# Setup-phase staging of weights and first-group activations: deeper weight slots, separate buffers laid over later tensors, and a new split of the permute work

A Trainium2 kernel in raw Bass, reviewed for correctness before it was run.

## The reference

~~~python
import numpy as np
import jax
import jax.numpy as jnp
def _softmax(x, axis=-1):
    return jax.nn.softmax(x, axis=axis)
def _gelu(x):
    return jax.nn.gelu(x, approximate=True)
def _silu(x):
    return jax.nn.silu(x)
def _sigmoid(x):
    return jax.nn.sigmoid(x)
def _layernorm(x, axis=-1, eps=1e-05):
    m = jnp.mean(x, axis=axis, keepdims=True)
    v = jnp.var(x, axis=axis, keepdims=True)
    return (x - m) / jnp.sqrt(v + eps)
def _scatter_add(tgt, idx, src, axis=0):
    return tgt.at[idx].add(src)
def _segment_sum(src, seg, n):
    return jax.ops.segment_sum(src, seg, n)
kernel_name = 'mk_adaln_ffn_d1_seqx_r8_fa4d2c'
def setup_inputs(seed: int=0):
    np.random.seed(seed)
    _w = jnp.asarray
    def _rec_inputs():
        import jax
        import jax.numpy as jnp
        _rk = jax.random.key(seed)
        x = -0.000125 + 0.9999 * jax.random.normal(jax.random.fold_in(_rk, 1), (128, 32, 512), jnp.float32)
        _lenS = 32 - jax.random.randint(jax.random.fold_in(_rk, 7), (128,), 0, max(1, 32 // 4) + 1, jnp.int32)
        _lenS2 = 32 - jax.random.randint(jax.random.fold_in(_rk, 8), (128,), 0, max(1, 32 // 4) + 1, jnp.int32)
        cond_128 = 0.0061147 + 1.02565 * jax.random.normal(jax.random.fold_in(_rk, 11), (128, 128), jnp.float32)
        fside_S_0 = -0.022604 + 0.987366 * jax.random.normal(jax.random.fold_in(_rk, 12), (32,), jnp.float32)
        return (x, cond_128, fside_S_0)
    x, cond_128, fside_S_0 = _rec_inputs()
    def _L0_cond_setup():
        import jax, jax.numpy as jnp
        import numpy as np
        from jax import lax
        N, C_IN, L = (32, 32, 512)
        C_OUT, K, GROUPS = (32, 9, 4)
        C_DIM, PAD, STRIDE = (128, 4, 1)
        key = jax.random.key(seed)
        k1, k2, k3, k4, k5 = jax.random.split(key, 5)
        x = jax.random.normal(k1, (N, C_IN, L), dtype=jnp.float32)
        c = jax.random.normal(k2, (N, C_DIM), dtype=jnp.float32)
        weight = jax.random.normal(k3, (C_OUT, C_IN // GROUPS, K), dtype=jnp.float32)
        c_weight = jax.random.normal(k4, (C_OUT, C_DIM), dtype=jnp.float32)
        bias = jax.random.normal(k5, (C_OUT,), dtype=jnp.float32)
        return {'x': x, 'c': c, 'weight': weight, 'c_weight': c_weight, 'bias': bias}
    _L0_cond_all = _L0_cond_setup()
    _L0_cond_in = {k: v for k, v in _L0_cond_all.items() if k in ('weight', 'c_weight')}
    del _L0_cond_all
    def _L0_ffn_setup():
        import jax, jax.numpy as jnp
        import numpy as np
        D = 512
        F = 1376
        B, S = (4, 256)
        key = jax.random.key(seed)
        k_x, k_g, k_u, k_d = jax.random.split(key, 4)
        scale = 0.02
        return {'x': jax.random.normal(k_x, (B, S, D), dtype=jnp.float32), 'W_gate': jax.random.normal(k_g, (F, D), dtype=jnp.float32) * scale, 'W_up': jax.random.normal(k_u, (F, D), dtype=jnp.float32) * scale, 'W_down': jax.random.normal(k_d, (D, F), dtype=jnp.float32) * scale}
    _L0_ffn_all = _L0_ffn_setup()
    _L0_ffn_in = {k: v for k, v in _L0_ffn_all.items() if k in ('W_gate', 'W_up', 'W_down')}
    del _L0_ffn_all
    return {'x': x, 'cond_128': cond_128, 'fside_S_0': fside_S_0, 'L0_cond_weight': _L0_cond_in['weight'], 'L0_cond_c_weight': _L0_cond_in['c_weight'], 'L0_ffn_W_gate': _L0_ffn_in['W_gate'], 'L0_ffn_W_up': _L0_ffn_in['W_up'], 'L0_ffn_W_down': _L0_ffn_in['W_down']}
def reference(x, cond_128, fside_S_0, L0_cond_weight, L0_cond_c_weight, L0_ffn_W_gate, L0_ffn_W_up, L0_ffn_W_down):
    import jax
    import jax.numpy as jnp
    def _L0_cond_ref(x, c, weight, c_weight, bias):
        import jax, jax.numpy as jnp
        import numpy as np
        from jax import lax
        N, C_IN, L = (32, 32, 512)
        C_OUT, K, GROUPS = (32, 9, 4)
        C_DIM, PAD, STRIDE = (128, 4, 1)
        out = lax.conv_general_dilated(x, weight, window_strides=(STRIDE,), padding=[(PAD, PAD)], dimension_numbers=('NCH', 'OIH', 'NCH'), feature_group_count=GROUPS)
        ctx = jnp.einsum('nd,od->no', c, c_weight)
        out = out + ctx[:, :, None] + bias[None, :, None]
        return out
    def _L0_ffn_ref(x, W_gate, W_up, W_down):
        import jax, jax.numpy as jnp
        import numpy as np
        D = 512
        F = 1376
        B, S = (4, 256)
        out_shape = x.shape[:-1] + (W_down.shape[0],)
        xt = x.reshape(-1, x.shape[-1])
        up = xt @ W_up.T
        gate = jax.nn.silu(xt @ W_gate.T)
        y = gate * up @ W_down.T
        return y.reshape(out_shape)
    x = x + _L0_ffn_ref(_L0_cond_ref(x, cond_128, L0_cond_weight, L0_cond_c_weight, fside_S_0), L0_ffn_W_gate, L0_ffn_W_up, L0_ffn_W_down)
    return x
_drawn_inputs = setup_inputs
def setup_inputs(seed=0):
    import zlib
    import numpy as np
    out = dict(_drawn_inputs(seed))
    spreads = {}
    factors = {}
    for name, (base, spread) in spreads.items():
        noise = np.random.default_rng([zlib.crc32(name.encode()), seed]).standard_normal(out[name].shape)
        drawn = base * np.exp(spread * noise) if base else spread * noise
        out[name] = jnp.asarray(drawn.astype(out[name].dtype))
    for name, factor in factors.items():
        out[name] = (out[name] * factor).astype(out[name].dtype)
    return out
~~~

## The kernel before

This version passed the check below.

~~~python
from contextlib import ExitStack
import concourse.bass as bass
from concourse import mybir
F32 = mybir.dt.float32
F32R = mybir.dt.float32r
BF16 = mybir.dt.bfloat16
ALU = mybir.AluOpType
ACT = mybir.ActivationFunctionType
P = 128
def adaln_ffn(nc, x, cond, bias, conv_w, ctx_w, w_gate, w_up, w_down, out):
    N, CH, L = x.shape
    _, CG, TAPS = conv_w.shape
    F = w_gate.shape[0]
    G = CH // CG
    PAD = TAPS // 2
    R = P // CG
    KC = L // P
    JJ = P // R
    WB = 4
    STEPS = L // R // WB
    TOK = WB * P
    OB = TOK // N
    FC = -(-F // P)
    HEAD_P = R - PAD
    HEAD0 = HEAD_P * CG
    HALO = TAPS - 1
    QN = HALO + R
    TB0 = (R - HALO) * CG
    ROW = L + PAD
    assert N == P and CG == 8 and R == 16 and KC == 4 and QN % 2 == 0 and CH * CG * TAPS == conv_w.shape[0] * conv_w.shape[1] * conv_w.shape[2]
    def width(fc):
        return min(P, F - fc * P)
    GU_LOADS = -(-FC // 2)
    LOADS = 2 * GU_LOADS + KC
    GU_UNITS = 2 * FC
    D_PARTS = -(-FC // 4)
    UNITS = GU_UNITS + KC * D_PARTS
    UNITS_PER_STEP = 3
    NAT = max(2 * ROW, F)
    NSLOT = 3
    NPERM = 3
    PERM_AHEAD = 2
    def unit_load(u):
        if u < GU_UNITS:
            return (u // FC) * GU_LOADS + (u % FC) // 2
        return 2 * GU_LOADS + (u - GU_UNITS) // D_PARTS
    def last_unit(load):
        return max(u for u in range(UNITS) if unit_load(u) == load)
    def permuter(u):
        return ("ACT", "ACT", "ACT", "POOL")[u % 4]
    def permuted(u):
        return sum(permuter(v) == permuter(u) for v in range(u + 1))
    def units_of(k):
        return range(UNITS_PER_STEP * k, min(UNITS_PER_STEP * (k + 1), UNITS))
    with ExitStack() as ctx:
        def sb(name, shape, dt=F32, stack=ctx):
            return stack.enter_context(nc.sbuf_tensor(name, shape, dt))
        def ps(name, shape):
            return ctx.enter_context(nc.psum_tensor(name, shape, F32))
        def sem(name):
            return ctx.enter_context(nc.semaphore(name))
        wgu_hi = sb("wgu_hi", [P, KC, 2, F], F32R)
        wgu_lo = sb("wgu_lo", [P, KC, 2, F], F32R)
        wd_hi = sb("wd_hi", [P, FC, L], F32R)
        wd_lo = sb("wd_lo", [P, FC, L], F32R)
        with ExitStack() as early:
            w_nat = sb("w_nat", [P, NSLOT, NAT], F32, early)
            w_perm = sb("w_perm", [P, NPERM, L], F32, early)
        h_hi = sb("h_hi", [P, KC, TOK], F32R)
        h_lo = sb("h_lo", [P, KC, TOK], F32R)
        g_hi = sb("g_hi", [P, 2, TOK], F32R)
        g_lo = sb("g_lo", [P, 2, TOK], F32R)
        stage = sb("stage", [P, 2, KC, TOK])
        x_in = sb("x_in", [P, CG, P])
        x_blk = sb("x_blk", [P, WB, R, CG])
        xt_hi = sb("xt_hi", [P, (2 * WB + 1) * P], F32R)
        xt_lo = sb("xt_lo", [P, (2 * WB + 1) * P], F32R)
        win = sb("win", [P, JJ, P])
        head = sb("head", [P, P])
        act_f = sb("act_f", [P, TOK])
        res = sb("res", [P, OB, L])
        ctxb = sb("ctxb", [P, G, P])
        toep = sb("toep", [P, G, QN, CG])
        ta_hi = sb("ta_hi", [P, P], F32R)
        ta_lo = sb("ta_lo", [P, P], F32R)
        tb_hi = sb("tb_hi", [P, P], F32R)
        tb_lo = sb("tb_lo", [P, P], F32R)
        ident = sb("ident", [P, P])
        ctx_w_rep = res[:, 0, :].rearrange("d (g p o) -> d g p o", g=G, p=R)
        cond_nat = res[:, 1, 0:P]
        cond_t = res[:, 1, P:2 * P]
        ctx_w_nat = res[0:CH, 1, 256:384]
        conv_w_t = res[0:CG * TAPS, 1, 384:384 + 3 * CH // 2].bitcast(BF16).rearrange("k (a o) -> k a o", a=3)
        conv_w_nat = res[0:CH, 1, 432:432 + CG * TAPS]
        conv_w_rest = res[0:CG * TAPS, 2, 160:160 + 2 * CH].rearrange("k (a o) -> k a o", a=2)
        SEL_W = QN + R - 1
        select = res[0:CG * TAPS, 2, 0:CG * SEL_W // 2].bitcast(BF16).rearrange("k (s c) -> k s c", c=CG)
        bias_nat = res[0:1, 2, 320:320 + CH]
        ones = res[0:1, 2, 352:352 + P]
        bias_rep = res[0:1, 3, :].rearrange("d (g p o) -> d g p o", g=G, p=R)
        acc = ps("acc", [P, OB, L])
        gate_ps = ps("gate_ps", [P, TOK])
        up_ps = ps("up_ps", [P, TOK])
        xt_ps = ps("xt_ps", [P, WB * P])
        conv_ps = ps("conv_ps", [P, WB * P])
        small_in = sem("small_in")
        consts = sem("consts")
        setup_t = sem("setup_t")
        parts = sem("parts")
        setup_c = sem("setup_c")
        setup_mm = sem("setup_mm")
        setup_done = sem("setup_done")
        w_loaded = [sem(f"w_loaded{i}") for i in range(NSLOT)]
        w_wrapped = sem("w_wrapped")
        w_permuted = {e: sem(f"w_permuted_{e}") for e in ("ACT", "POOL")}
        w_turned = sem("w_turned")
        w_hi_done = sem("w_hi_done")
        acc_free = sem("acc_free")
        x_loaded = sem("x_loaded")
        blocking = sem("blocking")
        x_blocked = sem("x_blocked")
        x_turned = sem("x_turned")
        xt_hi_done = sem("xt_hi_done")
        xt_lo_done = sem("xt_lo_done")
        t_hi_done = sem("t_hi_done")
        t_lo_done = sem("t_lo_done")
        conv_done = sem("conv_done")
        conv_out = sem("conv_out")
        staged = [sem(f"staged{i}") for i in range(KC)]
        h_hi_done = sem("h_hi_done")
        h_lo_done = sem("h_lo_done")
        h_read = sem("h_read")
        gate_done = sem("gate_done")
        sig_done = sem("sig_done")
        silu_done = sem("silu_done")
        up_done = sem("up_done")
        g_done = sem("g_done")
        g_hi_done = sem("g_hi_done")
        g_lo_done = sem("g_lo_done")
        g_read = sem("g_read")
        y_done = sem("y_done")
        res_loaded = [sem(f"res_loaded{i}") for i in range(OB)]
        y_stored = [sem(f"y_stored{i}") for i in range(OB)]
        def weight_views(u, wgu, wd):
            bank = acc[:, u % OB, :].rearrange("p (i f) -> p i f", f=P)
            if u < GU_UNITS:
                which, fc = u // FC, u % FC
                w = width(fc)
                return [(wgu[:, :, which, fc * P:fc * P + w], bank[:, :, 0:w])]
            dq, part = (u - GU_UNITS) // D_PARTS, (u - GU_UNITS) % D_PARTS
            f0, f1 = 4 * part, min(4 * part + 4, F // P)
            views = [(wd[:, f0:f1, dq * P:(dq + 1) * P], bank[:, 0:f1 - f0, :])]
            if part == D_PARTS - 1 and F % P:
                views.append((wd[0:F % P, f1, dq * P:(dq + 1) * P], bank[0:F % P, f1 - f0, :]))
            return views
        CPG = STEPS + 1
        LD = 16
        def split3(hi_w, lo_w, hi_x, lo_x):
            return ((hi_w, hi_x), (lo_w, hi_x), (hi_w, lo_x))
        def copy_block(eng, k):
            r0 = (k % 2) * WB * R
            eng.tensor_copy(x_blk[:], x_in[:, :, r0:r0 + WB * R].rearrange("n c (b r) -> n b r c", r=R)
                            ).then_inc(x_blocked, 1)
        def load_x(eng, grp, i):
            eng.dma_start(x_in[:], x[:, bass.ds(grp * CG, CG), i * P:(i + 1) * P]).then_inc(x_loaded, LD)
        def permute_w(eng, copy, u):
            n, w, at = unit_load(u), width(u % FC), (u % FC) % 2 * ROW + PAD
            eng.wait_ge(w_wrapped, n + 1)
            if u >= NPERM:
                eng.wait_ge(w_turned, u - NPERM + 1)
            copy(w_perm[0:w, u % NPERM, :].rearrange("f (i p j) -> f i p j", i=KC, p=R),
                 w_nat[0:w, n % NSLOT, at:at + L].rearrange("f (i j p) -> f i p j", i=KC, p=R)
                 ).then_inc(w_permuted[permuter(u)], 1)
        def load_w(eng, n):
            if n >= NSLOT:
                eng.wait_ge(w_turned, last_unit(n - NSLOT) + 1)
            slot = w_nat[:, n % NSLOT, :]
            if n < 2 * GU_LOADS:
                w, j = (w_gate, w_up)[n // GU_LOADS], n % GU_LOADS
                rows = min(2 * P, F - 2 * P * j)
                if rows == 2 * P:
                    dst = slot[:, 0:2 * ROW].rearrange("p (c l) -> p c l", c=2)[:, :, 0:L]
                    src = w[2 * P * j:2 * P * j + rows, :].rearrange("(c p) l -> p c l", p=P)
                else:
                    dst, src = slot[0:rows, 0:L], w[2 * P * j:2 * P * j + rows, :]
            else:
                dq = n - 2 * GU_LOADS
                dst, src = slot[:, 0:F], w_down[dq * P:(dq + 1) * P, :]
            eng.dma_start(dst, src).then_inc(w_loaded[n % NSLOT], LD)
        def windows(grp, i):
            if isinstance(grp, int) and i in (1, 2):
                return res[:, 2 * i - 2:2 * i, :].rearrange("p a (w n) -> p (a w) n", n=P)
            return win
        block = ctx.enter_context(nc.Block())
        @block.sync
        def _(sp):
            def stage_chunk(grp, i):
                sp.wait_ge(conv_out, CPG * grp + 2 * i + 3)
                for o in range(CG):
                    sp.dma_start(stage[:, o // OB, i, (o % OB) * P:(o % OB + 1) * P],
                                 windows(grp, i)[o:P:CG, :, :]).then_inc(staged[i], LD)
            def load_res(blk):
                for tt in range(OB):
                    sp.dma_start(res[:, tt, :], x[:, bass.ds(blk * OB + tt, 1), :]).then_inc(res_loaded[tt], LD)
            def store_y(blk, last=False):
                for tt in range(OB):
                    sp.wait_ge(acc_free, UNITS + OB * blk + tt + 1)
                    sp.dma_start(out[:, bass.ds(blk * OB + tt, 1), :], res[:, tt, :]).then_inc(y_stored[tt], LD)
                for tt in range(OB):
                    sp.wait_ge(y_stored[tt], LD * (blk + 1))
                if not last:
                    load_res(blk + 1)
            sp.dma_start(conv_w_nat, conv_w.rearrange("o c k -> o (c k)")).then_inc(small_in, LD)
            sp.dma_start(ctx_w_nat, ctx_w).then_inc(small_in, LD)
            sp.dma_start(cond_nat, cond).then_inc(small_in, LD)
            sp.dma_start(bias_nat, bias.rearrange("(a o) -> a o", a=1)).then_inc(small_in, LD)
            load_x(sp, 0, 0)
            for n in range(NSLOT):
                load_w(sp, n)
            for i in range(KC):
                stage_chunk(0, i)
            for i in (1, 2):
                sp.wait_ge(staged[i], LD * CG)
            load_res(0)
            def iteration(g, conv):
                if conv:
                    sp.wait_ge(x_blocked, STEPS * (g + 1))
                    load_x(sp, g + 1, 0)
                store_y(2 * g)
                if conv:
                    for i in range(KC):
                        if i < KC - 1:
                            sp.wait_ge(x_blocked, STEPS * (g + 1) + 2 * i + 2)
                            load_x(sp, g + 1, i + 1)
                        if i == 0:
                            sp.wait_ge(h_lo_done, 2 * KC * (g + 1))
                        stage_chunk(g + 1, i)
                store_y(2 * g + 1, last=not conv)
            with sp.Fori(0, G - 1) as g:
                iteration(g, True)
            iteration(G - 1, False)
        @block.gpsimd
        def _(pool):
            pool.memset(ident[:], 0.0).then_inc(consts, 1)
            pool.memset(res[0:CG * TAPS, 2, 0:CG * SEL_W // 2], 0.0).then_inc(consts, 1)
            pool.memset(ones, 1.0).then_inc(consts, 1)
            pool.memset(tb_hi[:, 0:TB0].bitcast(F32), 0.0).then_inc(consts, 1)
            pool.memset(tb_lo[:, 0:TB0].bitcast(F32), 0.0).then_inc(consts, 1)
            pool.wait_ge(consts, 5)
            pool.affine_select(out=ident[:], in_=ident[:], compare_op=ALU.not_equal, fill=1.0, base=0,
                               pattern=[[-1, P]], channel_multiplier=1).then_inc(consts, 1)
            sel = select[:, R - 1:R - 1 + TAPS, :]
            pool.affine_select(out=sel, in_=sel, compare_op=ALU.not_equal, fill=1.0, base=0,
                               pattern=[[-1, TAPS], [-TAPS, CG]], channel_multiplier=1).then_inc(consts, 1)
            def block_x(grp, k):
                if k % 2 == 0:
                    pool.wait_ge(x_loaded, LD * (KC * grp + k // 2 + 1))
                pool.wait_ge(x_turned, STEPS * grp + k)
                pool.sem_inc(blocking, 1)
                copy_block(pool, k)
            def wrap_w(n):
                pool.wait_ge(w_loaded[n % NSLOT], LD * (n // NSLOT + 1))
                both = n % GU_LOADS < GU_LOADS - 1 or FC % 2 == 0
                rows = P if both else width(FC - 1)
                v = w_nat[0:rows, n % NSLOT, 0:2 * ROW].rearrange("f (c l) -> f c l", c=2)[:, 0:2 if both else 1, :]
                pool.tensor_copy(v[:, :, L:ROW], v[:, :, 0:PAD]).then_inc(w_wrapped, 1)
            wrap_w(0)
            for k in range(STEPS):
                if k < STEPS - 1:
                    block_x(0, k + 1)
                for u in units_of(k):
                    ahead = u + PERM_AHEAD
                    if ahead < GU_UNITS:
                        if unit_load(ahead) != unit_load(ahead - 1):
                            wrap_w(unit_load(ahead))
                        if permuter(ahead) == "POOL":
                            permute_w(pool, pool.tensor_copy, ahead)
            with pool.Fori(0, G - 1) as g:
                for k in range(STEPS):
                    block_x(g + 1, k)
        @block.tensor
        def _(pe):
            def setup_transposes():
                pe.wait_ge(consts, 7)
                pe.wait_ge(small_in, 4 * LD)
                pe.transpose(xt_ps[0:CG * TAPS, 0:CH], conv_w_nat, ident[0:CH, 0:CH])
                pe.transpose(xt_ps[:, P:P + CH], ctx_w_nat, ident[0:CH, 0:CH])
                pe.transpose(xt_ps[:, 2 * P:3 * P], cond_nat, ident[:]).then_inc(setup_t, 1)
            def setup_products():
                pe.wait_ge(setup_c, 1)
                for q in range(QN):
                    bank, at = (gate_ps, up_ps)[q // (QN // 2)], (q % (QN // 2)) * CH
                    first = QN - 1 - q
                    for n in range(3):
                        mm = pe.matmul(bank[:, at:at + CH], select[:, first:first + R, :], conv_w_t[:, n, :],
                                       start=n == 0, stop=n == 2)
                mm.then_inc(setup_mm, 1)
                for g in range(G):
                    pe.matmul(conv_ps[:, g * P:(g + 1) * P], ctx_w_rep[:, g, :, :], cond_t, start=True, stop=False)
                    mm = pe.matmul(conv_ps[:, g * P:(g + 1) * P], bias_rep[:, g, :, :], ones, start=False, stop=True)
                mm.then_inc(setup_mm, 1)
            def turn_x(grp, k):
                pe.wait_ge(x_blocked, STEPS * grp + k + 1)
                if isinstance(grp, int) and k == 0:
                    pe.wait_ge(setup_c, 1)
                else:
                    pe.wait_ge(xt_lo_done, STEPS * grp + k)
                for b in range(WB):
                    mm = pe.transpose(xt_ps[:, b * P:(b + 1) * P], x_blk[:, b, :, :], ident[:])
                mm.then_inc(x_turned, 1)
            def conv_head(grp):
                pe.wait_ge(t_lo_done, grp + 1)
                pe.wait_ge(xt_lo_done, STEPS * grp + 1)
                if isinstance(grp, int):
                    pe.wait_ge(setup_done, 2)
                else:
                    pe.wait_ge(conv_out, CPG * grp)
                passes = split3(tb_hi, tb_lo, xt_hi, xt_lo)
                for n, (t, v) in enumerate(passes):
                    mm = pe.matmul(conv_ps[:, 0:P], t[:], v[:, 0:P], start=n == 0, stop=n == 2)
                mm.then_inc(conv_done, 1)
            def conv_step(grp, k):
                pe.wait_ge(xt_lo_done, STEPS * grp + min(k + 2, STEPS))
                pe.wait_ge(conv_out, CPG * grp + k + 1)
                at = (k % 2) * WB * P
                for n, (t, v) in enumerate(split3(ta_hi, ta_lo, xt_hi, xt_lo)):
                    pe.matmul(conv_ps[:], t[:], v[:, at:at + WB * P], start=n == 0, stop=False)
                cols = (WB if k < STEPS - 1 else WB - 1) * P
                for n, (t, v) in enumerate(split3(tb_hi, tb_lo, xt_hi, xt_lo)):
                    mm = pe.matmul(conv_ps[:, 0:cols], t[:], v[:, at + P:at + P + cols], start=False, stop=n == 2)
                mm.then_inc(conv_done, 1)
            def turn_w(u):
                n = unit_load(u)
                slot = w_nat[:, n % NSLOT, :]
                if u >= OB:
                    pe.wait_ge(acc_free, u - OB + 1)
                if u < GU_UNITS:
                    pe.wait_ge(w_permuted[permuter(u)], permuted(u))
                    fc = u % FC
                    w = width(fc)
                    for i in range(KC):
                        mm = pe.transpose(acc[:, u % OB, i * P:i * P + w], w_perm[0:w, u % NPERM, i * P:(i + 1) * P],
                                          ident[0:w, 0:w])
                else:
                    pe.wait_ge(w_loaded[n % NSLOT], LD * (n // NSLOT + 1))
                    part = (u - GU_UNITS) % D_PARTS
                    for s, fc in enumerate(range(4 * part, min(4 * part + 4, FC))):
                        w = width(fc)
                        mm = pe.transpose(acc[0:w, u % OB, s * P:(s + 1) * P], slot[:, fc * P:fc * P + w], ident[:])
                mm.then_inc(w_turned, 1)
            def product(bank, which, f, fresh_at=None, last_read=False, mark_first=False):
                w = width(f)
                for i in range(KC):
                    if fresh_at is not None:
                        pe.wait_ge(h_lo_done, fresh_at + i + 1)
                    for n, (wt, hv) in enumerate(split3(wgu_hi, wgu_lo, h_hi, h_lo)):
                        mm = pe.matmul(bank[0:w, :], wt[:, i, which, f * P:f * P + w], hv[:, i, :],
                                       start=i == 0 and n == 0, stop=i == KC - 1 and n == 2)
                        if mark_first and i == 0 and n == 0:
                            mm.then_inc(g_read, 1)
                    if last_read and i < KC - 1:
                        mm.then_inc(h_read, 1)
                return mm
            def down(t, blk, half, f):
                pe.wait_ge(g_lo_done, t + 1)
                w = width(f)
                for tt in range(OB):
                    if f == 0:
                        pe.wait_ge(acc_free, UNITS - OB + OB * blk + tt + 1)
                    at = slice(tt * P, (tt + 1) * P)
                    for n, (gs, wt) in enumerate(((g_hi, wd_hi), (g_hi, wd_lo), (g_lo, wd_hi))):
                        mm = pe.matmul(acc[:, tt, :], gs[0:w, (half * FC + f) % 2, at], wt[0:w, f, :], start=f == 0 and n == 0, stop=f == FC - 1 and n == 2)
                    if f == FC - 1 and tt < OB - 1:
                        mm.then_inc(y_done, 1)
                mm.then_inc(g_read, 1)
            setup_transposes()
            turn_x(0, 0)
            setup_products()
            for k in range(STEPS):
                if k < STEPS - 1:
                    turn_x(0, k + 1)
                for u in units_of(k):
                    turn_w(u)
                if k == 0:
                    conv_head(0)
                conv_step(0, k)
            for u in range(UNITS_PER_STEP * STEPS, UNITS):
                turn_w(u)
            pe.wait_ge(acc_free, UNITS)
            product(gate_ps, 0, 0, fresh_at=0).then_inc(gate_done, 1)
            product(up_ps, 1, 0, mark_first=True).then_inc(up_done, 1)
            def iteration(g, conv):
                for half in range(2):
                    blk = 2 * g + half
                    for f in range(FC):
                        t = blk * FC + f
                        nf = (f + 1) % FC
                        more = conv or half == 0 or f < FC - 1
                        if more:
                            pe.wait_ge(silu_done, t + 1)
                            product(gate_ps, 0, nf, fresh_at=KC * (blk + 1) if nf == 0 else None).then_inc(gate_done, 1)
                        if conv and half == 1 and f < STEPS:
                            turn_x(g + 1, f)
                        if more:
                            pe.wait_ge(g_done, t + 1)
                            product(up_ps, 1, nf, last_read=nf == FC - 1).then_inc(up_done, 1)
                        if conv and half == 1 and f == 0:
                            conv_head(g + 1)
                        if conv and half == 1 and 1 <= f <= STEPS:
                            conv_step(g + 1, f - 1)
                        down(t, blk, half, f)
            with pe.Fori(0, G - 1) as g:
                iteration(g, True)
            iteration(G - 1, False)
        @block.scalar
        def _(act):
            def hi(dst, src):
                return act.activation(dst, src, ACT.Copy)
            def split_toep(grp):
                if isinstance(grp, int):
                    act.wait_ge(setup_done, 1)
                else:
                    act.wait_ge(conv_done, CPG * grp)
                hi(ta_hi[:], toep[:, bass.ds(grp, 1), HALO:QN, :])
                hi(tb_hi[:, TB0:P], toep[:, bass.ds(grp, 1), 0:HALO, :]).then_inc(t_hi_done, 1)
            def split_x(grp, k):
                if k >= 2:
                    act.wait_ge(conv_done, CPG * grp + k)
                elif not isinstance(grp, int):
                    act.wait_ge(conv_done, CPG * grp)
                act.wait_ge(x_turned, STEPS * grp + k + 1)
                at = (k % 2) * WB * P
                last = hi(xt_hi[:, at:at + WB * P], xt_ps[:])
                if k % 2 == 0 and k > 0:
                    last = hi(xt_hi[:, 2 * WB * P:], xt_ps[:, 0:P])
                last.then_inc(xt_hi_done, 1)
            def split_w(u):
                act.wait_ge(w_turned, u + 1)
                for dst, src in weight_views(u, wgu_hi, wd_hi):
                    last = hi(dst, src)
                last.then_inc(w_hi_done, 1)
            def split_h(grp, half, first=False):
                blk = 2 * grp + half
                for i in range(KC):
                    act.wait_ge(staged[i], LD * CG * (grp + 1))
                    if first:
                        act.wait_ge(w_turned, UNITS)
                    elif i < KC - 1:
                        act.wait_ge(h_read, (KC - 1) * (blk - 1) + i + 1)
                    else:
                        act.wait_ge(up_done, FC * blk)
                    hi(h_hi[:, i, :], stage[:, half, i, :]).then_inc(h_hi_done, 1)
            def sigmoid(s, f, first=False):
                act.wait_ge(gate_done, s + 1)
                if not first:
                    act.wait_ge(g_lo_done, s)
                w = width(f)
                act.activation(act_f[0:w, :], gate_ps[0:w, :], ACT.Sigmoid).then_inc(sig_done, 1)
            def split_g(s, f, slot, first=False):
                act.wait_ge(g_done, s + 1)
                if not first:
                    act.wait_ge(g_read, s)
                w = width(f)
                hi(g_hi[0:w, slot, :], act_f[0:w, :]).then_inc(g_hi_done, 1)
            def weights(u):
                ahead = u + PERM_AHEAD
                if ahead < GU_UNITS and permuter(ahead) == "ACT":
                    permute_w(act, hi, ahead)
                split_w(u)
                for n in range(NSLOT, LOADS):
                    if last_unit(n - NSLOT) == u:
                        load_w(act, n)
            act.wait_ge(consts, 7)
            act.activation(head[0:1, 0:1], ones[0:1, 0:1], ACT.Sigmoid)
            split_x(0, 0)
            for u in range(PERM_AHEAD):
                if permuter(u) == "ACT":
                    permute_w(act, hi, u)
            split_toep(0)
            for k in range(STEPS):
                if k < STEPS - 1:
                    split_x(0, k + 1)
                if k % 2 == 0 and k < STEPS - 2:
                    act.wait_ge(x_blocked, k + 2)
                    load_x(act, 0, k // 2 + 1)
                for u in units_of(k):
                    weights(u)
            for u in range(UNITS_PER_STEP * STEPS, UNITS):
                weights(u)
            split_h(0, 0, first=True)
            sigmoid(0, 0, first=True)
            split_g(0, 0, 0, first=True)
            def iteration(g, conv):
                for half in range(2):
                    for f in range(FC):
                        s, nf = (2 * g + half) * FC + f + 1, (f + 1) % FC
                        if conv or half == 0 or f < FC - 1:
                            sigmoid(s, nf)
                            if conv and half == 0 and f == 0:
                                split_toep(g + 1)
                            if conv and half == 1 and f < STEPS:
                                split_x(g + 1, f)
                            if nf == FC - 1 and half == 0:
                                split_h(g, 1)
                            if nf == FC - 1 and half == 1 and conv:
                                split_h(g + 1, 0)
                            split_g(s, nf, (half * FC + f + 1) % 2)
            with act.Fori(0, G - 1) as g:
                iteration(g, True)
            iteration(G - 1, False)
        @block.vector
        def _(dve):
            def lo(dst, src, hi_part):
                return dve.tensor_tensor(dst, src, hi_part.bitcast(F32), ALU.subtract)
            def turn_small():
                dve.wait_ge(setup_t, 1)
                for n in range(3):
                    rest = xt_ps[0:CG * TAPS, 0:CH] if n == 0 else conv_w_rest[:, n - 1, :]
                    dve.tensor_copy(conv_w_t[:, n, :], rest).then_inc(parts, 1)
                    if n < 2:
                        dve.wait_ge(parts, 2 * n + 1)
                        dve.tensor_tensor(conv_w_rest[:, n, :], rest, conv_w_t[:, n, :], ALU.subtract).then_inc(parts, 1)
                        dve.wait_ge(parts, 2 * n + 2)
                dve.tensor_copy(cond_t, xt_ps[:, 2 * P:3 * P])
                dve.tensor_copy(ctx_w_rep, xt_ps[:, P:P + CH].rearrange("d (g a o) -> d g a o", g=G, a=1)
                                .broadcast_to([P, G, R, CG]))
                dve.wait_ge(small_in, 4 * LD)
                dve.tensor_copy(bias_rep, bias_nat.rearrange("d (g a o) -> d g a o", g=G, a=1)
                                .broadcast_to([1, G, R, CG])).then_inc(setup_c, 1)
            def finish_setup():
                dve.wait_ge(setup_mm, 1)
                for n, bank in enumerate((gate_ps, up_ps)):
                    q0 = n * (QN // 2)
                    last = dve.tensor_copy(toep[:, :, q0:q0 + QN // 2, :],
                                           bank[:, 0:QN // 2 * CH].rearrange("p (q g o) -> p g q o", g=G, o=CG))
                last.then_inc(setup_done, 1)
                dve.wait_ge(setup_mm, 2)
                dve.tensor_copy(ctxb[:].rearrange("p g n -> p (g n)"), conv_ps[:]).then_inc(setup_done, 1)
            def split_toep(grp):
                if isinstance(grp, int):
                    dve.wait_ge(setup_done, 2)
                dve.wait_ge(t_hi_done, grp + 1)
                lo(ta_lo[:].rearrange("p (q o) -> p q o", o=CG), toep[:, bass.ds(grp, 1), HALO:QN, :],
                   ta_hi[:].rearrange("p (q o) -> p q o", o=CG))
                lo(tb_lo[:, TB0:P], toep[:, bass.ds(grp, 1), 0:HALO, :], tb_hi[:, TB0:P]).then_inc(t_lo_done, 1)
            def split_x(grp, k):
                dve.wait_ge(xt_hi_done, STEPS * grp + k + 1)
                at = (k % 2) * WB * P
                last = lo(xt_lo[:, at:at + WB * P], xt_ps[:], xt_hi[:, at:at + WB * P])
                if k % 2 == 0 and k > 0:
                    last = lo(xt_lo[:, 2 * WB * P:], xt_ps[:, 0:P], xt_hi[:, 2 * WB * P:])
                last.then_inc(xt_lo_done, 1)
            def split_w(u):
                dve.wait_ge(w_hi_done, u + 1)
                for (dst, src), (hi_part, _) in zip(weight_views(u, wgu_lo, wd_lo), weight_views(u, wgu_hi, wd_hi)):
                    last = lo(dst, src, hi_part)
                last.then_inc(acc_free, 1)
            def read_head(grp):
                dve.wait_ge(conv_done, CPG * grp + 1)
                dve.tensor_tensor(head[HEAD0:P, :], conv_ps[HEAD0:P, 0:P], ctxb[HEAD0:P, bass.ds(grp, 1), :],
                                  ALU.add).then_inc(conv_out, 1)
            def read_conv(grp, k):
                i = k // 2
                if k % 2 == 0 and isinstance(grp, int):
                    if i == KC - 1:
                        dve.wait_ge(staged[0], LD * CG)
                elif k % 2 == 0 and i > 0:
                    dve.wait_ge(staged[i - 1], LD * CG * (grp + 1))
                elif k % 2 == 0:
                    dve.wait_ge(staged[KC - 1], LD * CG * grp)
                dve.wait_ge(conv_done, CPG * grp + k + 2)
                to = windows(grp, i)
                w0, n = (k % 2) * WB, WB if k < STEPS - 1 else WB - 1
                last = dve.tensor_tensor(to[:, w0:w0 + n, :], conv_ps[:, 0:n * P].rearrange("p (w n) -> p w n", w=n),
                                         ctxb[:, bass.ds(grp, 1), :].broadcast_to([P, n, P]), ALU.add)
                if k == STEPS - 1:
                    dve.tensor_tensor(to[0:HEAD0, JJ - 1, :], conv_ps[0:HEAD0, n * P:(n + 1) * P],
                                      ctxb[0:HEAD0, bass.ds(grp, 1), :], ALU.add)
                    dve.wait_ge(conv_out, CPG * grp + 1)
                    last = dve.tensor_copy(to[HEAD0:P, JJ - 1, :], head[HEAD0:P, :])
                last.then_inc(conv_out, 1)
            def split_h(blk, half):
                for i in range(KC):
                    dve.wait_ge(h_hi_done, KC * blk + i + 1)
                    lo(h_lo[:, i, :], stage[:, half, i, :], h_hi[:, i, :]).then_inc(h_lo_done, 1)
            def silu(s, f):
                dve.wait_ge(sig_done, s + 1)
                w = width(f)
                dve.tensor_tensor(act_f[0:w, :], gate_ps[0:w, :], act_f[0:w, :], ALU.mult).then_inc(silu_done, 1)
            def gated(s, f):
                dve.wait_ge(up_done, s + 1)
                dve.wait_ge(silu_done, s + 1)
                w = width(f)
                dve.tensor_tensor(act_f[0:w, :], up_ps[0:w, :], act_f[0:w, :], ALU.mult).then_inc(g_done, 1)
            def split_g(s, f, slot):
                dve.wait_ge(g_hi_done, s + 1)
                w = width(f)
                lo(g_lo[0:w, slot, :], act_f[0:w, :], g_hi[0:w, slot, :]).then_inc(g_lo_done, 1)
            def add_residual(blk):
                for tt in range(OB):
                    dve.wait_ge(res_loaded[tt], LD * (blk + 1))
                    if tt < OB - 1:
                        dve.wait_ge(y_done, (OB - 1) * blk + tt + 1)
                    else:
                        dve.wait_ge(g_read, FC * (blk + 1) + 1)
                    dve.tensor_tensor(res[:, tt, :], acc[:, tt, :], res[:, tt, :], ALU.add).then_inc(acc_free, 1)
            dve.wait_ge(x_loaded, LD)
            copy_block(dve, 0)
            turn_small()
            split_x(0, 0)
            finish_setup()
            split_toep(0)
            for k in range(STEPS):
                if k < STEPS - 1:
                    split_x(0, k + 1)
                for u in units_of(k):
                    split_w(u)
                if k == 0:
                    read_head(0)
                read_conv(0, k)
            for u in range(UNITS_PER_STEP * STEPS, UNITS):
                split_w(u)
            split_h(0, 0)
            silu(0, 0)
            gated(0, 0)
            split_g(0, 0, 0)
            def iteration(g, conv):
                for half in range(2):
                    blk = 2 * g + half
                    for f in range(FC):
                        s, nf = blk * FC + f + 1, (f + 1) % FC
                        if conv or half == 0 or f < FC - 1:
                            silu(s, nf)
                            if conv and half == 0 and f == 0:
                                split_toep(g + 1)
                            if conv and half == 1 and f < STEPS:
                                split_x(g + 1, f)
                            if nf == FC - 1 and (half == 0 or conv):
                                split_h(blk + 1, 1 - half)
                            gated(s, nf)
                            if conv and half == 1 and f == 0:
                                read_head(g + 1)
                            if conv and half == 1 and 1 <= f <= STEPS:
                                read_conv(g + 1, f - 1)
                            split_g(s, nf, (half * FC + f + 1) % 2)
                    add_residual(blk)
            with dve.Fori(0, G - 1) as g:
                iteration(g, True)
            iteration(G - 1, False)
_INS = ["x", "cond_128", "fside_S_0", "L0_cond_weight", "L0_cond_c_weight", "L0_ffn_W_gate", "L0_ffn_W_up", "L0_ffn_W_down"]
def kernel(**inputs):
    import numpy as np
    import concourse.bacc as bacc
    from concourse.bass_utils import run_bass_kernel_spmd
    nc = bacc.Bacc("TRN2", target_bir_lowering=False, num_devices=1)
    arrays, args = {}, []
    for name in _INS:
        a = np.ascontiguousarray(inputs[name])
        arrays[f"in_{name}"] = a
        args.append(nc.dram_tensor(f"in_{name}", a.shape, mybir.dt.from_np(a.dtype), kind="ExternalInput").ap())
    args.append(nc.dram_tensor("out_y", inputs["x"].shape, F32, kind="ExternalOutput").ap())
    adaln_ffn(nc, *args)
    r = run_bass_kernel_spmd(nc, [arrays], core_ids=[0])
    return r.results[0]["out_y"]
~~~

## The change

The change feeds the setup phase faster. Gate and up weights get six load slots instead of three, all four `w_down` row blocks get their own buffer `wd_nat`, and the first group's four activation tiles are loaded up front into `x_in` and `x_first`. Space comes from overlaying: the gate/up staging and `x_first` lie where `wd_hi`/`wd_lo` are written later, and `wd_nat` lies under `h_*`/`g_*`. The permute copies are divided two to one between the Scalar engine and GpSimd, in a pattern with period three.

~~~diff
--- before.py
+++ after.py
@@ -35,10 +35,9 @@
     GU_UNITS = 2 * FC
     D_PARTS = -(-FC // 4)
     UNITS = GU_UNITS + KC * D_PARTS
     UNITS_PER_STEP = 3
-    NAT = max(2 * ROW, F)
-    NSLOT = 3
+    NSLOT = 6
     NPERM = 3
     PERM_AHEAD = 2
     def unit_load(u):
         if u < GU_UNITS:
@@ -46,9 +45,9 @@
         return 2 * GU_LOADS + (u - GU_UNITS) // D_PARTS
     def last_unit(load):
         return max(u for u in range(UNITS) if unit_load(u) == load)
     def permuter(u):
-        return ("ACT", "ACT", "ACT", "POOL")[u % 4]
+        return ("ACT", "POOL", "ACT")[u % 3]
     def permuted(u):
         return sum(permuter(v) == permuter(u) for v in range(u + 1))
     def units_of(k):
         return range(UNITS_PER_STEP * k, min(UNITS_PER_STEP * (k + 1), UNITS))
@@ -60,13 +59,16 @@
         def sem(name):
             return ctx.enter_context(nc.semaphore(name))
         wgu_hi = sb("wgu_hi", [P, KC, 2, F], F32R)
         wgu_lo = sb("wgu_lo", [P, KC, 2, F], F32R)
+        with ExitStack() as early:
+            w_nat = sb("w_nat", [P, NSLOT, 2, ROW], F32, early)
+            w_perm = sb("w_perm", [P, NPERM, L], F32, early)
+            x_first = sb("x_first", [P, KC - 1, CG, P], F32, early)
         wd_hi = sb("wd_hi", [P, FC, L], F32R)
         wd_lo = sb("wd_lo", [P, FC, L], F32R)
         with ExitStack() as early:
-            w_nat = sb("w_nat", [P, NSLOT, NAT], F32, early)
-            w_perm = sb("w_perm", [P, NPERM, L], F32, early)
+            wd_nat = sb("wd_nat", [P, KC, F], F32, early)
         h_hi = sb("h_hi", [P, KC, TOK], F32R)
         h_lo = sb("h_lo", [P, KC, TOK], F32R)
         g_hi = sb("g_hi", [P, 2, TOK], F32R)
         g_lo = sb("g_lo", [P, 2, TOK], F32R)
@@ -110,13 +112,15 @@
         setup_c = sem("setup_c")
         setup_mm = sem("setup_mm")
         setup_done = sem("setup_done")
         w_loaded = [sem(f"w_loaded{i}") for i in range(NSLOT)]
+        wd_loaded = [sem(f"wd_loaded{i}") for i in range(KC)]
         w_wrapped = sem("w_wrapped")
         w_permuted = {e: sem(f"w_permuted_{e}") for e in ("ACT", "POOL")}
         w_turned = sem("w_turned")
         w_hi_done = sem("w_hi_done")
         acc_free = sem("acc_free")
+        x_first_loaded = [sem(f"x_first_loaded{i}") for i in range(KC)]
         x_loaded = sem("x_loaded")
         blocking = sem("blocking")
         x_blocked = sem("x_blocked")
         x_turned = sem("x_turned")
@@ -156,37 +160,34 @@
         CPG = STEPS + 1
         LD = 16
         def split3(hi_w, lo_w, hi_x, lo_x):
             return ((hi_w, hi_x), (lo_w, hi_x), (hi_w, lo_x))
-        def copy_block(eng, k):
+        def x_place(grp, i):
+            return x_first[:, i - 1] if isinstance(grp, int) and i > 0 else x_in[:]
+        def load_x(eng, grp, i):
+            eng.dma_start(x_place(grp, i), x[:, bass.ds(grp * CG, CG), i * P:(i + 1) * P]
+                          ).then_inc(x_first_loaded[i] if isinstance(grp, int) else x_loaded, LD)
+        def copy_block(eng, grp, k):
             r0 = (k % 2) * WB * R
-            eng.tensor_copy(x_blk[:], x_in[:, :, r0:r0 + WB * R].rearrange("n c (b r) -> n b r c", r=R)
+            eng.tensor_copy(x_blk[:], x_place(grp, k // 2)[:, :, r0:r0 + WB * R].rearrange("n c (b r) -> n b r c", r=R)
                             ).then_inc(x_blocked, 1)
-        def load_x(eng, grp, i):
-            eng.dma_start(x_in[:], x[:, bass.ds(grp * CG, CG), i * P:(i + 1) * P]).then_inc(x_loaded, LD)
         def permute_w(eng, copy, u):
-            n, w, at = unit_load(u), width(u % FC), (u % FC) % 2 * ROW + PAD
+            n, w = unit_load(u), width(u % FC)
             eng.wait_ge(w_wrapped, n + 1)
             if u >= NPERM:
                 eng.wait_ge(w_turned, u - NPERM + 1)
             copy(w_perm[0:w, u % NPERM, :].rearrange("f (i p j) -> f i p j", i=KC, p=R),
-                 w_nat[0:w, n % NSLOT, at:at + L].rearrange("f (i j p) -> f i p j", i=KC, p=R)
+                 w_nat[0:w, n % NSLOT, u % FC % 2, PAD:ROW].rearrange("f (i j p) -> f i p j", i=KC, p=R)
                  ).then_inc(w_permuted[permuter(u)], 1)
         def load_w(eng, n):
             if n >= NSLOT:
                 eng.wait_ge(w_turned, last_unit(n - NSLOT) + 1)
-            slot = w_nat[:, n % NSLOT, :]
-            if n < 2 * GU_LOADS:
-                w, j = (w_gate, w_up)[n // GU_LOADS], n % GU_LOADS
-                rows = min(2 * P, F - 2 * P * j)
-                if rows == 2 * P:
-                    dst = slot[:, 0:2 * ROW].rearrange("p (c l) -> p c l", c=2)[:, :, 0:L]
-                    src = w[2 * P * j:2 * P * j + rows, :].rearrange("(c p) l -> p c l", p=P)
-                else:
-                    dst, src = slot[0:rows, 0:L], w[2 * P * j:2 * P * j + rows, :]
+            w, j = (w_gate, w_up)[n // GU_LOADS], n % GU_LOADS
+            rows = w[2 * P * j:min(2 * P * (j + 1), F), :]
+            if rows.shape[0] == 2 * P:
+                dst, src = w_nat[:, n % NSLOT, :, 0:L], rows.rearrange("(c p) l -> p c l", p=P)
             else:
-                dq = n - 2 * GU_LOADS
-                dst, src = slot[:, 0:F], w_down[dq * P:(dq + 1) * P, :]
+                dst, src = w_nat[0:rows.shape[0], n % NSLOT, 0, 0:L], rows
             eng.dma_start(dst, src).then_inc(w_loaded[n % NSLOT], LD)
         def windows(grp, i):
             if isinstance(grp, int) and i in (1, 2):
                 return res[:, 2 * i - 2:2 * i, :].rearrange("p a (w n) -> p (a w) n", n=P)
@@ -214,9 +215,16 @@
             sp.dma_start(ctx_w_nat, ctx_w).then_inc(small_in, LD)
             sp.dma_start(cond_nat, cond).then_inc(small_in, LD)
             sp.dma_start(bias_nat, bias.rearrange("(a o) -> a o", a=1)).then_inc(small_in, LD)
             load_x(sp, 0, 0)
-            for n in range(NSLOT):
+            load_w(sp, 0)
+            load_x(sp, 0, 1)
+            load_w(sp, 1)
+            load_w(sp, 2)
+            load_x(sp, 0, 2)
+            load_w(sp, 3)
+            load_x(sp, 0, 3)
+            for n in range(4, NSLOT):
                 load_w(sp, n)
             for i in range(KC):
                 stage_chunk(0, i)
             for i in (1, 2):
@@ -252,18 +260,20 @@
             sel = select[:, R - 1:R - 1 + TAPS, :]
             pool.affine_select(out=sel, in_=sel, compare_op=ALU.not_equal, fill=1.0, base=0,
                                pattern=[[-1, TAPS], [-TAPS, CG]], channel_multiplier=1).then_inc(consts, 1)
             def block_x(grp, k):
-                if k % 2 == 0:
-                    pool.wait_ge(x_loaded, LD * (KC * grp + k // 2 + 1))
+                if isinstance(grp, int):
+                    pool.wait_ge(x_first_loaded[k // 2], LD)
+                elif k % 2 == 0:
+                    pool.wait_ge(x_loaded, LD * (KC * (grp - 1) + k // 2 + 1))
                 pool.wait_ge(x_turned, STEPS * grp + k)
                 pool.sem_inc(blocking, 1)
-                copy_block(pool, k)
+                copy_block(pool, grp, k)
             def wrap_w(n):
                 pool.wait_ge(w_loaded[n % NSLOT], LD * (n // NSLOT + 1))
                 both = n % GU_LOADS < GU_LOADS - 1 or FC % 2 == 0
                 rows = P if both else width(FC - 1)
-                v = w_nat[0:rows, n % NSLOT, 0:2 * ROW].rearrange("f (c l) -> f c l", c=2)[:, 0:2 if both else 1, :]
+                v = w_nat[0:rows, n % NSLOT, 0:2 if both else 1, :]
                 pool.tensor_copy(v[:, :, L:ROW], v[:, :, 0:PAD]).then_inc(w_wrapped, 1)
             wrap_w(0)
             for k in range(STEPS):
                 if k < STEPS - 1:
@@ -330,9 +340,8 @@
                     mm = pe.matmul(conv_ps[:, 0:cols], t[:], v[:, at + P:at + P + cols], start=False, stop=n == 2)
                 mm.then_inc(conv_done, 1)
             def turn_w(u):
                 n = unit_load(u)
-                slot = w_nat[:, n % NSLOT, :]
                 if u >= OB:
                     pe.wait_ge(acc_free, u - OB + 1)
                 if u < GU_UNITS:
                     pe.wait_ge(w_permuted[permuter(u)], permuted(u))
@@ -341,13 +350,14 @@
                     for i in range(KC):
                         mm = pe.transpose(acc[:, u % OB, i * P:i * P + w], w_perm[0:w, u % NPERM, i * P:(i + 1) * P],
                                           ident[0:w, 0:w])
                 else:
-                    pe.wait_ge(w_loaded[n % NSLOT], LD * (n // NSLOT + 1))
+                    dq = n - 2 * GU_LOADS
+                    pe.wait_ge(wd_loaded[dq], LD)
                     part = (u - GU_UNITS) % D_PARTS
                     for s, fc in enumerate(range(4 * part, min(4 * part + 4, FC))):
                         w = width(fc)
-                        mm = pe.transpose(acc[0:w, u % OB, s * P:(s + 1) * P], slot[:, fc * P:fc * P + w], ident[:])
+                        mm = pe.transpose(acc[0:w, u % OB, s * P:(s + 1) * P], wd_nat[:, dq, fc * P:fc * P + w], ident[:])
                 mm.then_inc(w_turned, 1)
             def product(bank, which, f, fresh_at=None, last_read=False, mark_first=False):
                 w = width(f)
                 for i in range(KC):
@@ -466,11 +476,14 @@
                 ahead = u + PERM_AHEAD
                 if ahead < GU_UNITS and permuter(ahead) == "ACT":
                     permute_w(act, hi, ahead)
                 split_w(u)
-                for n in range(NSLOT, LOADS):
+                for n in range(NSLOT, 2 * GU_LOADS):
                     if last_unit(n - NSLOT) == u:
                         load_w(act, n)
+                        if n == 2 * GU_LOADS - 1:
+                            for dq in range(KC):
+                                act.dma_start(wd_nat[:, dq, :], w_down[dq * P:(dq + 1) * P, :]).then_inc(wd_loaded[dq], LD)
             act.wait_ge(consts, 7)
             act.activation(head[0:1, 0:1], ones[0:1, 0:1], ACT.Sigmoid)
             split_x(0, 0)
             for u in range(PERM_AHEAD):
@@ -479,11 +492,8 @@
             split_toep(0)
             for k in range(STEPS):
                 if k < STEPS - 1:
                     split_x(0, k + 1)
-                if k % 2 == 0 and k < STEPS - 2:
-                    act.wait_ge(x_blocked, k + 2)
-                    load_x(act, 0, k // 2 + 1)
                 for u in units_of(k):
                     weights(u)
             for u in range(UNITS_PER_STEP * STEPS, UNITS):
                 weights(u)
@@ -603,10 +613,10 @@
                         dve.wait_ge(y_done, (OB - 1) * blk + tt + 1)
                     else:
                         dve.wait_ge(g_read, FC * (blk + 1) + 1)
                     dve.tensor_tensor(res[:, tt, :], acc[:, tt, :], res[:, tt, :], ALU.add).then_inc(acc_free, 1)
-            dve.wait_ge(x_loaded, LD)
-            copy_block(dve, 0)
+            dve.wait_ge(x_first_loaded[0], LD)
+            copy_block(dve, 0, 0)
             turn_small()
             split_x(0, 0)
             finish_setup()
             split_toep(0)
~~~

## The check

The check is the build for the chip, then a run in the instruction-level simulator with its race detector on. The run must end, and the outputs must be finite and agree with the reference within bounds. The ways it can end:

A. it passes
B. a data race: two accesses to the same memory (SBUF, PSUM or DRAM) that nothing orders, a PSUM bank conflict among them
C. a semaphore race: a wait that different increments can meet, or an increment or clear that is not ordered with a wait and can change what the wait sees
D. deadlock or hang: instructions wait on each other for ever, whether the build finds the cycle, the simulator stops, or the run times out
E. NaN or inf turns up in an output or on the way
F. wrong values: finite, but they differ from the reference by more than the check allows
G. a read of memory that was never written or still holds another tile's data, or an access out of bounds
H. the build refuses the kernel: no space, an operand or instruction that the hardware rules do not allow, or a check of the builder such as low-precision accumulation
I. the chip stops the program with an error

## The review, before the run

Constants: FC=11, GU_UNITS=22, UNITS=34, GU_LOADS=6, STEPS=8, NPERM=3, PERM_AHEAD=2.

**Permute ownership (least trust).** `permuter(u)` is now `("ACT", "POOL", "ACT")[u % 3]`, so units 1, 4, 7, … belong to POOL. Each unit below 22 must be permuted exactly once by its owner.

- ACT has a prologue, `for u in range(PERM_AHEAD): if permuter(u) == "ACT"`. It used to cover units 0 and 1. Now it covers unit 0 only.
- POOL has no such prologue. After `wrap_w(0)` it only visits `ahead = u + PERM_AHEAD`, so the lowest unit it considers is 2 and its first own unit is 4.
- Unit 1 is therefore permuted by nobody. The old pattern gave POOL units 3, 7, …, all reachable through `ahead`.

Trace of the waits:

- PE `turn_w(0)` needs ACT count 1. This arrives, and `w_turned` becomes 1.
- PE `turn_w(1)` waits `w_permuted["POOL"] >= permuted(1)`, which is 1.
- POOL at k=0 runs `block_x(0, 1)`, `wrap_w(1)` and `wrap_w(2)`, then `permute_w` for unit 4. There `eng.wait_ge(w_turned, u - NPERM + 1)` asks for 2.
- `w_turned` reaches 2 only when `turn_w(1)` finishes. PE and POOL wait on each other.
- ACT gets through `weights(0)` and the permute of unit 3, which needs `w_turned >= 1`. It then stops in `split_w(1)` at `w_turned >= 2`.
- DVE stops in its own `split_w(1)` on `w_hi_done >= 2`. SP stops in `stage_chunk` on `conv_out`.

Nothing else increments `w_permuted_POOL`, so no engine can break the cycle.

**Overlay of `w_nat`, `w_perm`, `x_first` on `wd_hi`/`wd_lo`.** The sizes are 24768 + 6144 + 12288 = 43200 bytes against 45056. The first overlaying write is `split_w(22)`, behind `w_turned >= 23`. By then PE has passed every `w_permuted` wait and the `x_blocked >= 8` wait of `turn_x(0, 7)`. All readers are ordered; safe by design.

**Overlay of `wd_nat` on `h_*`/`g_*`.** It takes 22016 bytes of 24576. `split_h(..., first=True)` waits `w_turned >= UNITS`, after the last PE read. Later `g_*` writes follow from it. Safe.

**Total SBUF.** The final layout sums to 211968 bytes per partition, unchanged. The Trainium skill's SBUF page gives about 208 KiB usable (212992), so it fits. Both early stacks are freed before the tensors that reuse their space.

**Load slots.** Loads 6 to 11 wait for `last_unit(n - 6) + 1`, that is 2, 4, 6, 8, 10, 11. That covers both the wrap and the permute of the old slot. `w_loaded` thresholds of 16 and 32 match two loads per slot. The `wd_nat` DMAs are issued once, at u=10, each with its own semaphore.

**First-group x.** There are four loads, each with its own `x_first_loaded[i]`. `x_loaded` now starts at group 1, and `KC * (grp - 1)` matches. The reload of `x_in` waits for `x_blocked >= STEPS * (g + 1)`. Safe.

**Shapes and indices.** `w_nat[0:w, slot, u % FC % 2, PAD:ROW]` has 512 columns, equal to the old flat offset. The odd sixth load has 96 rows and only half 0 is wrapped and read. `x_first[:, i - 1]` is a partial index and yields [128, 8, 128]. No unwritten bytes are read.

**Before the stall.** The setup matmuls and the PSUM bank use are as in the passing version. `wd_nat` has not been loaded and `wd_hi` has not been written by then, so no race should be reported earlier. Numerics are untouched.

Chances: A 2%, B 2%, C 1%, D 91%, E 0%, F 1%, G 1%, H 2%, I 0%.
Forecast: D.

## The result

The version deadlocked.

~~~text
DeadlockException: Deadlock detected!
simulate(): machine quiescent with 35 timeline(s) still parked — deadlock:
  core 0 I-2936: parked on SemWait { wait: SyncWait { sync_type: semaphore, id: 120, ant_name: Some("w_turned"), wait_mode: sem_ge_imm, wait_value: Some(2), wait_reg: None }, receive_overhead_ns: 8 }
  core 0 I-2938: parked on DeviceAcquire { device: Engine { engine: Activation, component: WAIT_STAGE }, role: OTHER, parts: DeviceParts { mask: 65535, mode: 0 } }
  core 0 I-3589: parked on SemWait { wait: SyncWait { sync_type: semaphore, id: 121, ant_name: Some("w_hi_done"), wait_mode: sem_ge_imm, wait_value: Some(2), wait_reg: None }, receive_overhead_ns: 7 }
  core 0 I-3591: parked on DeviceAcquire { device: Engine { engine: DVE, component: WAIT_STAGE }, role: OTHER, parts: DeviceParts { mask: 65535, mode: 0 } }
  core 0 I-3593: parked on DeviceAcquire { device: Engine { engine: DVE, component: WAIT_STAGE }, role: OTHER, parts: DeviceParts { mask: 65535, mode: 0 } }
  core 0 I-3595: parked on DeviceAcquire { device: Engine { engine: DVE, component: WAIT_STAGE }, role: OTHER, parts: DeviceParts { mask: 65535, mode: 0 } }
  core 0 I-3597: parked on DeviceAcquire { device: Engine { engine: DVE, component: WAIT_STAGE }, role: OTHER, parts: DeviceParts { mask: 65535, mode: 0 } }
  core 0 I-3598: parked on DeviceAcquire { device: Engine { engine: DVE, component: WAIT_STAGE }, role: OTHER, parts: DeviceParts { mask: 65535, mode: 0 } }
  core 0 I-3600: parked on DeviceAcquire { device: Engine { engine: DVE, component: WAIT_STAGE }, role: OTHER, parts: DeviceParts { mask: 65535, mode: 0 } }
  core 0 I-3602: parked on DeviceAcquire { device: Engine { engine: DVE, component: WAIT_STAGE }, role: OTHER, parts: DeviceParts { mask: 65535, mode: 0 } }
  core 0 I-3604: parked on DeviceAcquire { device: Engine { engine: DVE, component: WAIT_STAGE }, role: OTHER, parts: DeviceParts { mask: 65535, mode: 0 } }
  core 0 I-3612: parked on DeviceAcquire { device: Engine { engine: DVE, component: ISSUE_QUEUE }, role: OTHER, parts: DeviceParts { mask: 65535, mode: 0 } }
  core 0 I-380: parked on SemWait { wait: SyncWait { sync_type: semaphore, id: 120, ant_name: Some("w_turned"), wait_mode: sem_ge_imm, wait_value: Some(2), wait_reg: None }, receive_overhead_ns: 35 }
  core 0 I-383: parked on DeviceAcquire { device: Engine { engine: Pool, component: WAIT_STAGE }, role: OTHER, parts: DeviceParts { mask: 65535, mode: 0 } }
  core 0 I-615: parked on DeviceAcquire { device: Engine { engine: PE, component
~~~

## The repair

A later version passed the same check. Against the failing version:

~~~diff
--- before.py
+++ after.py
@@ -275,6 +275,9 @@
                 v = w_nat[0:rows, n % NSLOT, 0:2 if both else 1, :]
                 pool.tensor_copy(v[:, :, L:ROW], v[:, :, 0:PAD]).then_inc(w_wrapped, 1)
             wrap_w(0)
+            for u in range(PERM_AHEAD):
+                if permuter(u) == "POOL":
+                    permute_w(pool, pool.tensor_copy, u)
             for k in range(STEPS):
                 if k < STEPS - 1:
                     block_x(0, k + 1)
~~~

## Why

**The lines.** The change set `return ("ACT", "POOL", "ACT")[u % 3]`, so POOL owns units 1, 4, 7, …, 19. The code that issues the permutes was not moved to match.

ACT has a prologue, `for u in range(PERM_AHEAD): if permuter(u) == "ACT"`. It visits units 0 and 1 and now permutes only unit 0. After that, ACT and POOL both visit `ahead = u + PERM_AHEAD` only, which starts at 2. POOL has no prologue, so no engine permutes unit 1. Under the old pattern units 0 and 1 both belonged to ACT, and POOL's first unit was 3, which `ahead` reaches.

**Order of events, up to the stall within k = 0 of the setup loops:**

- PE runs `turn_w(0)` once ACT has permuted unit 0, and `w_turned` becomes 1. Its next instruction group, `turn_w(1)`, waits `pe.wait_ge(w_permuted[permuter(u)], permuted(u))`, which is POOL's count at 1 or more. That count is 0.
- POOL runs `wrap_w(0)`, `block_x(0, 1)`, `wrap_w(1)` and `wrap_w(2)`, then the permute of unit 4. There `eng.wait_ge(w_turned, u - NPERM + 1)` asks for 4 − 3 + 1 = 2. The message shows a wait on `w_turned` for 2 (I-380), with the next parked instruction, I-383, in Pool's wait stage.
- ACT passes the permute of unit 2, `split_w(0)` and the permute of unit 3 (which needs `w_turned` at 1). It then stops in `split_w(1)`, which needs 2. I-2936 fits, with I-2938 parked behind it in Activation's wait stage.
- DVE stops in its own `split_w(1)` at `w_hi_done` 2. That is I-3589.

In code order, POOL's only remaining increments of its count start with unit 4. That permute waits for the second increment of `w_turned`, which comes at the end of `turn_w(1)`, and `turn_w(1)` waits for POOL's count. No engine can move.

POOL's wait is not the excess one. Units 1 and 4 share `w_perm` slot 1, since both are 1 modulo NPERM. Without that wait, unit 4 would fill the slot, raise the count to 1 and let `turn_w(1)` transpose unit 4's data as unit 1 (not run).

**The repair.** It is one hunk of three lines, and all three belong to the cure. POOL gets the prologue that ACT already had, and `if permuter(u) == "POOL"` selects unit 1. That permute waits only for `w_wrapped` at 1. The `wrap_w(0)` directly before it supplies this, and since u < NPERM there is no `w_turned` wait.

POOL's count becomes 1, `turn_w(1)` runs, `w_turned` reaches 2, and unit 4's permute may proceed. The place after `wrap_w(0)` matters: POOL is the only engine that raises `w_wrapped`, so the same lines before it would make POOL wait for itself (not run). Unit 1's data is really produced, so this is a cure and does not merely silence the check.

The overlays, the six slots, `wd_nat`, `x_first` and their semaphores are untouched by the repair. The version with only this hunk added passed, so they had no part in the failure. Another small repair would be a pattern such as `("ACT", "ACT", "POOL")`, which leaves units 0 and 1 with ACT (not run).

**Not settled.** The message is cut off at PE, so PE's wait on POOL's count is not printed; it follows from the code and from the three waits that are. No run shows whether the change makes setup faster.

## On a chip

It would do harm: the waits are ordinary semaphore waits in the program itself, and no instruction ever supplies the missing increment, so PE, POOL, ACT and DVE would stop there too. The Trainium skill's page on debugging hangs lists an unsatisfiable set of semaphore waits as a cause of kernel hangs, which end in the runtime's execution timeout; no run on a chip is shown.

## The review in hindsight

The review was right in both cause and letter. The deciding step was the requirement that each unit below 22 "must be permuted exactly once by its owner", followed by listing which units each engine's code visits: ACT's prologue plus `ahead`, POOL's `ahead` alone. That left unit 1 with no producer.

It then worked out the thresholds, and the printed message agrees with three of them: `w_turned` at 2 for POOL, `w_turned` at 2 for ACT, and `w_hi_done` at 2 for DVE. Its places for PE and SP follow from the code, but the cut message does not show them.

One point was left out, without effect on the verdict. Units 1 and 4 use the same `w_perm` slot, so POOL's wait is a needed guard and the missing permute is the part to repair. The arguments that closed the overlays, slot reuse and first-group loads are consistent with the later pass, which left those lines unchanged.

## What to carry to other kernels

When work is dealt out among engines by an index pattern and issued some steps ahead, list for every index which engine owns it and which line of that engine's code visits it, with the first few indices before the lookahead begins included. Changing the pattern means checking the prologue of each engine that can now own an early index. Compare the total of increments each engine will issue with the largest value its consumer waits for: here POOL owned seven units and its code issued six.
